# adaLN mLSTM block followed by a top-two mixture-of-experts feed-forward layer

A Trainium2 kernel in raw Bass, and a series of changes to it. Each change is traced through the code, then its result is given.

The kernel takes a batch row by row, and each engine's `body` runs a turn of N expert steps for row b while row `m1` = b + 1 finishes its mLSTM part and row `m2` = b + 2 starts it. In each step the tensor engine makes the up product, the scalar engine applies Relu, the vector engine multiplies by the gate, and the result is split into `hg_hi` and `hg_lo` for the down product LAG steps later. The `hg_lo` subtraction is shared between the Pool engine, which takes the steps in `POOL_STEPS`, and the vector engine. Four `hg` slots rotate by step number, PSUM banks hold the partial results, and explicit semaphores with running counts order every exchange between engines.

## The inputs

The reference program's inputs, by name, type and shape:

~~~text
L0_attn_x: float32 [8, 512, 128]
L0_attn_norm_w: float32 [128]
L0_attn_Wq: float32 [64, 128]
L0_attn_Wk: float32 [64, 128]
L0_attn_Wv: float32 [64, 128]
L0_attn_wi_w: float32 [1, 128]
L0_attn_wi_b: float32 [1]
L0_attn_wf_w: float32 [1, 128]
L0_attn_wf_b: float32 [1]
L0_attn_Wo: float32 [64, 128]
L0_attn_bo: float32 [64]
L0_attn_Wout: float32 [128, 64]
L0_ffn_Wr: float32 [128, 8]
L0_ffn_br: float32 [8]
L0_ffn_W1: float32 [8, 128, 256]
L0_ffn_b1: float32 [8, 256]
L0_ffn_W2: float32 [8, 256, 128]
L0_ffn_b2: float32 [8, 128]
L0_c: float32 [8, 128]
L0_wmod: float32 [128, 768]
~~~

## The kernel

This version passes the check below. Parts that the changes do not touch are left out, as marked.

~~~python
import concourse.bass as bass
from concourse import mybir
from contextlib import ExitStack
def adaln_mlstm_moe_kernel(
    nc: bass.Bass,
    x_in: bass.AP,
    norm_w: bass.AP,
    Wq: bass.AP,
    Wk: bass.AP,
    Wv: bass.AP,
    wi_w: bass.AP,
    wi_b: bass.AP,
    wf_w: bass.AP,
    wf_b: bass.AP,
    Wo: bass.AP,
    bo: bass.AP,
    Wout: bass.AP,
    Wr: bass.AP,
    br: bass.AP,
    W1: bass.AP,
    b1: bass.AP,
    W2: bass.AP,
# ... lines 23 to 26 left out
):
# ... lines 28 to 30 left out
    ALU = mybir.AluOpType
    ACT = mybir.ActivationFunctionType
    P = 128
    B, T, D = x_in.shape
    DH = Wq.shape[0]
    E = Wr.shape[1]
    FF = W1.shape[2]
    NT = T // P
    NU = FF // P
    N = E * NU
    LAG = 3
    NMOD = wmod.shape[1] // D
    LN_EPS, RMS_EPS = 1e-5, 1e-6
    SCALE = float(DH) ** -0.5
    FAR = 1e30
    NZ = DH + 2
    NVO = NZ + DH
    NS = DH + 1
    LO = 32
    GK = LO + E
    R_C, R_B1, R_WI, R_WF, R_NORM, R_END = 0, B, B + E * NU, B + E * NU + 1, B + E * NU + 2, B + E * NU + 3
    WIDTH = [T - P * j for j in range(NT)]
    START = [sum(WIDTH[:j]) for j in range(NT)]
    NW = sum(WIDTH)
    CONSTS = 8 + E
    POOL_STEPS = (1, 8, 9, 10, 11, 12, 13, 14, 15)
    ctx = ExitStack()
    with ctx:
        def sb(name, shape, dt=fp32):
            return ctx.enter_context(nc.sbuf_tensor(name, shape, dt))
        def sem(name):
            return ctx.enter_context(nc.semaphore(name))
        ident = sb("ident", [P, P])
        ones = sb("ones", [P, P])
        tri = sb("tri", [P, P])
        far = sb("far", [P, P])
# ... lines 67 to 104 left out
        stats = [sb(f"stats{k}", [P, NT, 6]) for k in range(2)]
        mv = [sb(f"mv{k}", [P, NT, 2]) for k in range(2)]
        var_eps = [sb(f"var_eps{k}", [P, NT]) for k in range(2)]
        rstd = [sb(f"rstd{k}", [P, NT]) for k in range(2)]
        xn = [sb(f"xn{k}", [P, NT, D]) for k in range(2)]
        hT = sb("hT", [D, T])
        sq = sb("sq", [D, T])
        ms_eps = sb("ms_eps", [P, NT])
        rms = sb("rms", [P, NT])
        rms2 = sb("rms2", [P, NT])
        rms_inv = sb("rms_inv", [P, NT])
        kk = sb("kk", [2 * DH, T], fp32r)
        qq = sb("qq", [2 * DH, T], fp32r)
# ... lines 118 to 149 left out
        bank = [ctx.enter_context(nc.psum_tensor(f"bank{k}", [P, 512], fp32)) for k in range(8)]
# ... lines 151 to 187 left out
        s_rs = [sem(f"s_rs{k}") for k in range(2)]
        s_xc = [sem(f"s_xc{k}") for k in range(2)]
        s_xn = [sem(f"s_xn{k}") for k in range(2)]
        s_xT = sem("s_xT")
        s_hT = sem("s_hT")
        s_sq = sem("s_sq")
        s_qk = sem("s_qk")
        s_qkT = sem("s_qkT")
        s_kqlo = sem("s_kqlo")
        s_qz = sem("s_qz")
        s_ms = sem("s_ms")
        s_mse = sem("s_mse")
        s_rms = sem("s_rms")
# ... lines 201 to 254 left out
        def vzo(j, start, stop):
            o = j % 2 * NVO
            return (bA, bB)[j // 2][:, o + start:o + stop]
# ... lines 258 to 260 left out
        def row(ap, b):
            return ap[:, bass.ds(b * T, T)]
        def bcast(ap, n):
            return ap.unsqueeze(2).to_broadcast([ap.shape[0], ap.shape[1], n])
        def wait_apart(eng, of, value):
            value = eng.to_reg(value)
            eng.wait_ge(s_const, CONSTS)
            eng.wait_ge(of, value)
        def los(n, by_pool):
            return sum(1 for m in range(n + 1) if (m % N in POOL_STEPS) == by_pool)
        def last_turns(body):
            body(B - 3, True, True, False, lambda n: True)
            body(B - 2, True, False, False, lambda n: True)
            body(B - 1, False, False, False, lambda n: n < N)
        @block.sync
        def _(sp):
            def load_x(b, n, of):
                sp.dma_start(x_all[:, b * T:(b + n) * T].rearrange("p (j d) -> p j d", j=n * NT),
                             x_v[b:b + n].rearrange("b p j d -> p b j d").rearrange("p b j d -> p (b j) d")).then_inc(of, 16)
            sp.dma_start(small_rows[R_C:R_C + B, :], c_in).then_inc(s_small, 16)
            sp.dma_start(small_rows[R_B1:R_WI, :], b1.rearrange("e (u f) -> (e u) f", f=P)).then_inc(s_small, 16)
            sp.dma_start(small_rows[R_WI:R_WF, :], wi_w).then_inc(s_small, 16)
            load_x(0, 1, s_x0)
            sp.dma_start(wout_raw[:, :], Wout).then_inc(s_wqko, 16)
            sp.dma_start(wmod_sb[:, :], wmod).then_inc(s_wmod, 16)
            load_x(1, 1, s_x_row1)
            sp.dma_start(wr_sb[:, :], Wr).then_inc(s_bc, 16)
            sp.dma_start(zb_bc[:, 0:1], wi_b.partition_broadcast(P)).then_inc(s_bc, 16)
            sp.dma_start(zb_bc[:, 1:2], wf_b.partition_broadcast(P)).then_inc(s_bc, 16)
            sp.dma_start(bo_bc[:, :], bo.partition_broadcast(P)).then_inc(s_bc, 16)
            sp.dma_start(br_bc[:, :], br.partition_broadcast(P)).then_inc(s_bc, 16)
            sp.dma_start(w1_raw[:, :, :], W1.rearrange("e h f -> h e f")).then_inc(s_w1, 16)
            sp.dma_start(w2_raw[:, :, :, :].rearrange("f e u h -> f (e u) h"),
                         W2.rearrange("e (u f) h -> f (e u) h", f=P)).then_inc(s_w2, 16)
            sp.dma_start(b2_raw[0:E, :], b2).then_inc(s_b2, 16)
            sp.dma_start(b2_raw[LO:LO + E, :], b2).then_inc(s_b2, 16)
            load_x(2, B - 2, s_x_rest)
            with sp.Fori(0, B) as b:
                sp.wait_ge(s_o, b + 1)
                sp.dma_start(out_v[bass.ds(b, 1)].rearrange("b p j d -> p (b j) d"),
                             row(x_all, b).rearrange("p (j d) -> p j d", j=NT)).then_inc(s_out, 16)
            sp.wait_ge(s_out, 16 * B)
        @block.gpsimd
        def _(pool):
            g = nc.gpsimd
            pool.dma_start(vo_raw[0:DH, :], Wv).then_inc(s_wvo, 16)
            pool.dma_start(vo_raw[DH:2 * DH, :], Wo).then_inc(s_wvo, 16)
            g.memset(ident[:, :], 0.0).then_inc(s_pool, 1)
            g.memset(tri[:, :], 1.0).then_inc(s_pool, 1)
            g.memset(far[:, :], 0.0).then_inc(s_pool, 1)
# ... lines 311 to 313 left out
            g.affine_select(out=ident[:, :], in_=ident[:, :], compare_op=ALU.not_equal, fill=1.0, base=0,
                            pattern=[[-1, P]], channel_multiplier=1).then_inc(s_const, 1)
            g.memset(ones[:, :], 1.0).then_inc(s_const, 1)
            g.memset(mean_col[:, :], 1.0 / D).then_inc(s_const, 1)
            g.memset(neg_row[:, :], -3e38).then_inc(s_const, 1)
# ... lines 319 to 324 left out
            pool.wait_ge(s_const, CONSTS)
            def norm(k, b, first=False):
                wait_apart(pool, s_mv[k], b + 1)
                g.tensor_scalar(var_eps[k][:, :], mv[k][:, :, 1], LN_EPS, None, ALU.add).then_inc(s_ve[k], 1)
                if k == 0 and not first:
                    wait_apart(pool, s_xT, b)
                g.tensor_tensor(xn[k][:, :, :], row(x_all, b).rearrange("p (j d) -> p j d", j=NT),
                                bcast(mv[k][:, :, 0], D), ALU.subtract).then_inc(s_xc[k], 1)
                pool.wait_ge(s_ve[k], b + 1)
                g.tensor_tensor(rstd[k][:, :], var_eps[k][:, :], minus_half[:, :], ALU.pow).then_inc(s_rs[k], 1)
                pool.wait_ge(s_xc[k], b + 1)
                wait_apart(pool, s_rs[k], b + 1)
                g.tensor_tensor(xn[k][:, :, :], xn[k][:, :, :], bcast(rstd[k][:, :], D), ALU.mult).then_inc(s_xn[k], 1)
            def body(b, end, start, ahead, live):
                m1, m2 = b + 1, b + 2
                for t in range(LAG, N + LAG):
                    if t == 7 and end:
                        norm(1, m1)
                    if t == 8 and start:
                        pool.wait_ge(s_mse, m2 + 1)
                        g.tensor_tensor(rms[:, :], ms_eps[:, :], minus_half[:, :], ALU.pow).then_inc(s_rms, 1)
                    if t == 5 and ahead:
                        norm(0, b + 3)
                    if t == 10 and end:
                        pool.wait_ge(s_h2, m1 + 1)
                        pool.wait_ge(s_h2hi, m1 + 1)
                        g.tensor_tensor(row(h2_lo, m1), h2T[:, :], row(h2_hi, m1).bitcast(fp32), ALU.subtract).then_inc(s_h2lo, 1)
                    if live(t - 1) and (t - 1) % N in POOL_STEPS:
                        k = (t - 1) % 4
                        pool.wait_ge(s_hghi, b * N + t)
                        g.tensor_tensor(hg_lo[k][:, :], hg[k][:, :], hg_hi[k][:, :].bitcast(fp32), ALU.subtract).then_inc(s_lo_pool, 1)
            norm(0, 0, first=True)
            g.memset(sel, 0.0).then_inc(s_sel0, 1)
            pool.wait_ge(s_sel0, 1)
# ... lines 359 to 372 left out
            last_turns(body)
        @block.scalar
        def _(act):
            a = nc.scalar
            act.dma_start(small_rows[R_WF:R_NORM, :], wf_w).then_inc(s_small, 16)
            act.dma_start(small_rows[R_NORM:R_END, :], norm_w.rearrange("(a n) -> a n", a=1)).then_inc(s_small, 16)
            act.dma_start(qk_raw[0:DH, :], Wq).then_inc(s_wqko, 16)
            act.dma_start(qk_raw[DH:2 * DH, :], Wk).then_inc(s_wqko, 16)
            act.wait_ge(s_cols, 1)
            a.activation(tanh_c[:, :], cols[:, R_C:R_C + B], ACT.Tanh, scale=0.5).then_inc(s_tanhc, 1)
            act.wait_ge(s_mods, 1)
            def weights(p, j):
                last = a.activation(ew[:, START[j]:START[j] + P], mb[:, j, :], ACT.Exp, bias=a_col[:, j:j + 1], scale=-1.0)
                if j < NT - 1:
                    last = a.activation(ew[:, START[j] + P:START[j] + WIDTH[j]], bB[:, P * (j + 1):T],
                                        ACT.Exp, bias=a_col[:, j:j + 1], scale=-1.0)
                last.then_inc(s_E, 1)
            def body(b, end, start, ahead, live, weights_hi=False):
                m1, m2 = b + 1, b + 2
                for t in range(LAG, N + LAG):
                    if live(t):
                        n = t % N
                        act.wait_ge(s_up, b * N + (t + 1))
                        a.activation(hid[n % 4][:, :], up_bank[n % 2][:, :], ACT.Relu,
                                     bias=cols[:, R_B1 + n:R_B1 + n + 1]).then_inc(s_hid, 1)
                    if t == 10 and end:
                        a.activation(row(h2_hi, m1), bC[:, :], ACT.Identity, bias=mods[:, 3, bass.ds(m1, 1)],
                                     scale=mods[:, 4, bass.ds(m1, 1)]).then_inc(s_h2hi, 1)
                    if t == N - 1 and end:
                        act.wait_ge(s_gT, m1 + 1)
                        a.activation(row(gateT, m1)[0:E, :], gate_bank[0][0:E, :], ACT.Copy).then_inc(s_ghi, 1)
                    if t == 7 and start:
                        act.wait_ge(s_qk, m2 + 1)
                        a.activation(kk[DH:2 * DH, :], bB[DH:2 * DH, :], ACT.Copy)
                        a.activation(qq[0:DH, :], bB[0:DH, :], ACT.Copy).then_inc(s_qkT, 1)
                    if live(t - 1):
                        k = (t - 1) % 4
                        act.wait_ge(s_hg, b * N + t)
                        a.activation(hg_hi[k][:, :], hg[k][:, :], ACT.Copy).then_inc(s_hghi, 1)
                    if weights_hi and t == 7:
                        act.wait_ge(s_w1, 16)
                        a.activation(w1_hi[:, :, :], w1_raw[:, :, :], ACT.Copy).then_inc(s_whi, 1)
                        act.wait_ge(s_w2, 16)
                        a.activation(w2_hi[:, :, :, :], w2_raw[:, :, :, :], ACT.Copy).then_inc(s_whi, 1)
                    if t == 4 and end:
                        act.wait_ge(s_hhT, m1 + 1)
                        a.activation(hhT[:, :], bB[0:DH, :], ACT.Copy).then_inc(s_hhc, 1)
                    if t == 5 and start:
                        act.wait_ge(s_xT, m2 + 1)
                        a.activation(hT[:, :], bA[:, :], ACT.Identity, bias=mods[:, 0, bass.ds(m2, 1)],
                                     scale=mods[:, 1, bass.ds(m2, 1)]).then_inc(s_hT, 1)
                    if t == 6 and start:
                        a.activation(sq[:, :], bA[:, :], ACT.Square, bias=mods[:, 0, bass.ds(m2, 1)],
                                     scale=mods[:, 1, bass.ds(m2, 1)]).then_inc(s_sq, 1)
                    if t == 9 and end:
                        act.wait_ge(s_x2T, m1 + 1)
                        a.activation(h2T[:, :], bC[:, :], ACT.Identity, bias=mods[:, 3, bass.ds(m1, 1)],
                                     scale=mods[:, 4, bass.ds(m1, 1)]).then_inc(s_h2, 1)
                    if t == 10 and start:
                        act.wait_ge(s_zo, m2 + 1)
                        a.activation(th[:, :, :], zo[:, :, :], ACT.Tanh, scale=0.5).then_inc(s_th, 1)
                    if t == 12 and end:
                        act.wait_ge(s_td, m1 + 1)
                        a.activation(top_e2[:, :], top_d[:, :], ACT.Exp).then_inc(s_te, 1)
                    if start and t in (14, 15, 16):
                        if t == 14:
                            act.wait_ge(s_mask, m2 + 1)
                        if t == 16:
                            weights(m2, 3)
                        weights(m2, t - 14)
                if live(N - 1):
                    act.wait_ge(s_dn, b * N + N)
                    a.activation(y_sb[:, :], y_bank[:, :], ACT.Copy, scale=mods[:, 5, bass.ds(b, 1)]).then_inc(s_ysb, 1)
            body(-2, False, True, True, lambda n: False, weights_hi=True)
            body(-1, True, True, True, lambda n: n >= N)
# ... lines 448 to 451 left out
        def _(dve):
            v = nc.vector
            def norm_stats(k, b):
                for j in range(NT):
                    last = v.bn_stats(stats[k][:, j, :], x_all[:, bass.ds(b * T + j * P, P)])
                last.then_inc(s_st[k], 1)
            def norm_aggr(k, b):
                wait_apart(dve, s_st[k], b + 1)
                for j in range(NT):
                    last = v.bn_aggr(mv[k][:, j, :], stats[k][:, j, :])
                last.then_inc(s_mv[k], 1)
            dve.wait_ge(s_colsT, 1)
            v.tensor_copy(cols[:, :], bank[0][:, 0:R_END]).then_inc(s_cols, 1)
            dve.wait_ge(s_tanhc, 1)
            v.scalar_tensor_tensor(silu_c[:, :], tanh_c[:, :], 1.0, cols[:, R_C:R_C + B], ALU.add, ALU.mult).then_inc(s_silu, 1)
            dve.wait_ge(s_x0, 16)
            norm_stats(0, 0)
            norm_aggr(0, 0)
            dve.wait_ge(s_wT, 1)
            nw = cols[:, R_NORM:R_NORM + 1]
            v.tensor_scalar(wqk[:, :], bank[1][:, 0:2 * DH], nw, SCALE, ALU.mult, ALU.mult)
            v.tensor_scalar(wvzo[:, 0:DH], bank[2][:, 0:DH], nw, None, ALU.mult)
            v.tensor_scalar(wvzo[:, DH:NZ], cols[:, R_WI:R_WF + 1], nw, None, ALU.mult)
            v.tensor_scalar(wvzo[:, NZ:NVO], bank[2][:, DH:2 * DH], nw, None, ALU.mult)
            v.tensor_copy(woutT[:, :], bank[3][0:DH, 0:D]).then_inc(s_proj, 1)
            dve.wait_ge(s_mod, 1)
            md = bank[4][:, 0:NMOD * B].rearrange("p (m b) -> p m b", m=NMOD)
            for m in (3, 0):
                v.tensor_scalar(mods[:, m, :], md[:, m, :], 0.5, None, ALU.mult)
                last = v.tensor_scalar(mods[:, m + 1, :], md[:, m + 1, :], 0.5, 1.0, ALU.mult, ALU.add)
            last.then_inc(s_mods, 1)
            for n, m in enumerate((2, 5)):
                v.tensor_scalar(sign_g[:, n, :], md[:, m, :], 0.0, 1.0, ALU.is_ge, ALU.mult)
                v.tensor_scalar(mods[:, m, :], md[:, m, :], 0.5, 0.25, ALU.mult, ALU.max)
                last = v.tensor_scalar(mag_g[:, n, :], md[:, m, :], -0.5, 0.25, ALU.mult, ALU.max)
            last.then_inc(s_dve0, 1)
            dve.wait_ge(s_dve0, 1)
            v.tensor_scalar(sign_g[:, :, :], sign_g[:, :, :], 2.0, -1.0, ALU.mult, ALU.add)
            v.tensor_tensor(mag_g[:, 0, :], mag_g[:, 0, :], mods[:, 2, :], ALU.max)
            v.tensor_tensor(mag_g[:, 1, :], mag_g[:, 1, :], mods[:, 5, :], ALU.max).then_inc(s_dve0, 1)
            dve.wait_ge(s_dve0, 2)
            v.tensor_tensor(mods[:, 2, :], sign_g[:, 0, :], mag_g[:, 0, :], ALU.mult)
            v.tensor_tensor(mods[:, 5, :], sign_g[:, 1, :], mag_g[:, 1, :], ALU.mult).then_inc(s_dve0, 1)
            dve.wait_ge(s_const, CONSTS)
            def row_diag():
                dve.wait_ge(s_dve0, 3)
                v.tensor_tensor(diag_ga[:, :, :], ident[:, :].unsqueeze(1).to_broadcast([P, B, D]),
                                bcast(mods[:, 2, :], D), ALU.mult).then_inc(s_diag, 1)
            def row_weights():
                dve.wait_ge(s_gab, 2)
                for n in range(2):
                    v.scalar_tensor_tensor(wout_ga[:, 4 * n:4 * n + 4, :],
                                           bank[n][0:DH, :].rearrange("p (b d) -> p b d", b=4), 0.5,
                                           woutT[:, :].unsqueeze(1).to_broadcast([DH, 4, D]),
                                           ALU.mult, ALU.mult).then_inc(s_wga, 1)
            def b2_parts():
                dve.wait_ge(s_sel0, 3)
                v.tensor_copy(sel_r[:, :, :], sel).then_inc(s_sel, 1)
                v.memset(b2_hi[:, :].bitcast(fp32), 0.0)
                v.memset(b2_lo[:, :].bitcast(fp32), 0.0).then_inc(s_b2z, 1)
                dve.wait_ge(s_b2z, 1)
                dve.wait_ge(s_b2, 32)
                v.tensor_copy(b2_hi[0:E, :], b2_raw[0:E, :])
                v.tensor_copy(b2_hi[LO:LO + E, :], b2_raw[LO:LO + E, :]).then_inc(s_b2h, 1)
                dve.wait_ge(s_b2h, 1)
                v.tensor_tensor(b2_lo[0:E, :], b2_raw[0:E, :], b2_hi[0:E, :].bitcast(fp32), ALU.subtract).then_inc(s_b2l, 1)
            def scores_times_weights(m, j):
                src = (bC[:, 0:T], bA[:, 0:WIDTH[1]], bC[:, 0:WIDTH[2]], bA[:, WIDTH[1]:T])[j]
                dve.wait_ge(s_E, m * NT + (1, 2, 4, 3)[j])
                dve.wait_ge(s_S, m * NT + (1, 3, 4, 3)[j])
                w = ew[:, START[j]:START[j] + WIDTH[j]]
                v.tensor_tensor(w, w, src, ALU.mult).then_inc(s_P, 1)
            def body(b, end, start, ahead, live, first=False):
                m1, m2 = b + 1, b + 2
                def middle(t):
                    if end:
                        if t == 3:
                            dve.wait_ge(s_den, m1 * 2 + 2)
                            v.reciprocal(rden[:, :], den[:, :]).then_inc(s_rd, 1)
                        if t == 6:
                            wait_apart(dve, s_x1, m1 + 1)
                            norm_stats(1, m1)
                        if t == 11:
                            dve.wait_ge(s_lgp, m1 + 1)
                            v.tensor_tensor(lg[:, :, :], bC[:, 0:NT * E].rearrange("p (j e) -> p j e", j=NT),
                                            br_bc[:, :].unsqueeze(1).to_broadcast([P, NT, E]), ALU.add).then_inc(s_lg, 1)
                        if t == 12:
                            dve.wait_ge(s_mx, m1 + 1)
                            v.tensor_tensor(top_d[:, :], mx[:, :, 1], mx[:, :, 0], ALU.subtract).then_inc(s_td, 1)
                            for j in range(NT):
                                last = v.max_index(ix[:, j, :], mx[:, j, :], lg[:, j, :])
                            last.then_inc(s_ix, 1)
                        if t == 13:
                            dve.wait_ge(s_te, m1 + 1)
                            v.tensor_scalar(top_s[:, :], top_e2[:, :], 1.0, None, ALU.add).then_inc(s_ts, 1)
                            dve.wait_ge(s_ix, m1 + 1)
                            v.tensor_tensor(gate_a[:, :, :], iota_b, ix[:, :, 0:1].to_broadcast([P, NT, E]), ALU.is_equal)
                            v.tensor_tensor(gate_b[:, :, :], iota_b, ix[:, :, 1:2].to_broadcast([P, NT, E]), ALU.is_equal)
                    if start:
                        if t == 7:
                            dve.wait_ge(s_qkT, m2 + 1)
                            v.tensor_tensor(kk[0:DH, :], bB[DH:2 * DH, :], kk[DH:2 * DH, :].bitcast(fp32), ALU.subtract)
                            v.tensor_tensor(qq[DH:2 * DH, :], bB[0:DH, :], qq[0:DH, :].bitcast(fp32), ALU.subtract).then_inc(s_kqlo, 1)
                        if t == 8:
                            v.tensor_copy(qz[DH:2 * DH, :], qq[0:DH, :]).then_inc(s_qz, 1)
                        if t == 9:
                            dve.wait_ge(s_rms, m2 + 1)
                            v.tensor_tensor(rms2[:, :], rms[:, :], rms[:, :], ALU.mult).then_inc(s_rms2, 1)
                            v.reciprocal(rms_inv[:, :], rms[:, :])
                            v.tensor_copy(vs[:, :, DH], rms[:, :])
                    if ahead and t == 4:
                        norm_stats(0, b + 3)
                def after(t):
                    if end:
                        if t == 3:
                            dve.wait_ge(s_rd, m1 + 1)
                            v.tensor_tensor(hh[:, :, :], uh[:, :, :], bcast(rden[:, :], DH), ALU.mult).then_inc(s_hh, 1)
                        if t == 5:
                            dve.wait_ge(s_x1p, m1 + 1)
                            v.tensor_tensor(row(x_all, m1), row(x_all, m1), bC[:, :], ALU.add).then_inc(s_x1, 1)
                        if t == 6:
                            norm_aggr(1, m1)
# ... lines 574 to 581 left out
                    if end and t == 13:
                        dve.wait_ge(s_g1, m1 + 1)
                        v.tensor_tensor(top_g[:, 1, :], top_g[:, 0, :], top_e2[:, :], ALU.mult).then_inc(s_g2, 1)
                        v.tensor_tensor(gate_a[:, :, :], gate_a[:, :, :], bcast(top_g[:, 0, :], E), ALU.mult)
                        dve.wait_ge(s_g2, m1 + 1)
                        v.tensor_tensor(gate_b[:, :, :], gate_b[:, :, :], bcast(top_g[:, 1, :], E), ALU.mult).then_inc(s_gab2, 1)
                        dve.wait_ge(s_gab2, m1 + 1)
                        v.tensor_tensor(gates[:, :, :], gate_a[:, :, :], gate_b[:, :, :], ALU.add).then_inc(s_gates, 1)
                    if start:
                        if t == 7:
                            dve.wait_ge(s_ms, m2 + 1)
                            v.tensor_scalar(ms_eps[:, :], bA[:, 0:NT], RMS_EPS, None, ALU.add).then_inc(s_mse, 1)
                        if t == 9:
                            dve.wait_ge(s_vz, m2 + 1)
# ... lines 596 to 604 left out
                            wait_apart(dve, s_z, m2 + 1)
                            v.tensor_tensor_scan(zp[:, :], ones[:, 0:NT - 1], zg[:, 0:NT - 1, 1], 0.0, ALU.mult, ALU.add).then_inc(s_zp, 1)
                            dve.wait_ge(s_rms2, m2 + 1)
                            for h in range(2):
# ... lines 609 to 617 left out
                        if t == 13:
                            dve.wait_ge(s_Mb, m2 + 1)
                            v.tensor_tensor(mb[:, :, :], bB[:, :].rearrange("p (j t) -> p j t", j=NT),
                                            far[:, :].unsqueeze(1).to_broadcast([P, NT, P]), ALU.add).then_inc(s_mask, 1)
                        if t in (14, 15):
                            scores_times_weights(m2, t - 14)
# ... lines 624 to 630 left out
                for t in range(LAG, N + LAG):
                    if live(t):
                        n, k = t % N, t % 4
                        dve.wait_ge(s_gb, b * E + (t // NU + 1))
                        dve.wait_ge(s_hid, b * N + (t + 1))
                        v.tensor_tensor(hg[k][:, :], hid[k][:, :], gate_bank[n // NU % 2][:, :], ALU.mult).then_inc(s_hg, 1)
                    if t == N - 1 and end:
                        dve.wait_ge(s_ghi, m1 + 1)
                        v.tensor_tensor(row(gateT, m1)[LO:LO + E, :], gate_bank[0][0:E, :],
                                        row(gateT, m1)[0:E, :].bitcast(fp32), ALU.subtract).then_inc(s_glo, 1)
                    middle(t)
                    if live(t - 1) and (t - 1) % N not in POOL_STEPS:
                        k = (t - 1) % 4
                        dve.wait_ge(s_hghi, b * N + t)
                        v.tensor_tensor(hg_lo[k][:, :], hg[k][:, :], hg_hi[k][:, :].bitcast(fp32), ALU.subtract).then_inc(s_lo_dve, 1)
                    after(t)
                    if first and t == 6:
                        row_diag()
                    if first and t == 17:
                        row_weights()
                    if first and t == 10:
                        b2_parts()
                if start:
# ... lines 654 to 657 left out
                    dve.wait_ge(s_den, m2 * 2 + 1)
                    v.scalar_tensor_tensor(den[:, :], pv[:, :, DH], -1.0, den[:, :], ALU.mult, ALU.max).then_inc(s_den, 1)
                if live(N - 1):
                    dve.wait_ge(s_yT, b + 1)
                    v.tensor_tensor(row(x_all, b), row(x_all, b), bC[:, :], ALU.add).then_inc(s_o, 1)
            F0 = 8
            pv = bA[:, 0:NT * NS].rearrange("p (j n) -> p j n", j=NT)
# ... lines 665 to 671 left out
            with dve.Fori(0, B - 3) as b:
                body(b, True, True, True, lambda n: True)
            last_turns(body)
        @block.tensor
        def _(pe):
            t_ = nc.tensor
            pe.wait_ge(s_const, 3)
            pe.wait_ge(s_small, 80)
            t_.transpose(bank[0][:, 0:R_END], small_rows[:, :], ident[0:R_END, 0:R_END]).then_inc(s_colsT, 1)
            pe.wait_ge(s_wqko, 48)
            pe.wait_ge(s_wvo, 32)
            t_.transpose(bank[1][:, 0:2 * DH], qk_raw[:, :], ident[:, :])
            t_.transpose(bank[2][:, 0:2 * DH], vo_raw[:, :], ident[:, :])
            t_.transpose(bank[3][0:DH, 0:D], wout_raw[:, :], ident[:, :]).then_inc(s_wT, 1)
            pe.wait_ge(s_silu, 1)
            pe.wait_ge(s_wmod, 16)
            for m in range(NMOD):
                last = t_.matmul(bank[4][:, m * B:(m + 1) * B], wmod_sb[:, m * D:(m + 1) * D], silu_c[:, :], start=True, stop=True)
            last.then_inc(s_mod, 1)
            pe.wait_ge(s_proj, 1)
            pe.wait_ge(s_const, CONSTS)
            def row_weights(n):
                pe.wait_ge(s_diag, 1)
                t_.matmul(bank[n][:, :], ones[:, :], diag_ga[:, 4 * n:4 * n + 4, :].rearrange("p b d -> p (b d)"),
                          start=True, stop=True).then_inc(s_gab, 1)
            def scores(j, dst):
                t_.matmul(dst, kk[:, j * P:(j + 1) * P], qq[:, j * P:T], start=True, stop=False)
                t_.matmul(dst, kk[:, j * P:(j + 1) * P], qz[:, j * P:T], start=False, stop=True).then_inc(s_S, 1)
            def chain(b, end, start, t):
                m1, m2 = b + 1, b + 2
                if end:
                    if t == 4:
                        pe.wait_ge(s_rd, m1 + 1)
                        dg = diag_ga[:, :, :].rearrange("p b d -> p (b d)")[:, bass.ds(m1 * D, D)]
                        for j in range(NT):
                            t_.matmul(bC[:, j * P:(j + 1) * P], hT[:, j * P:(j + 1) * P], dg, start=j == 0, stop=False,
                                      skip_group_check=True)
                        wait_apart(pe, s_hh, m1 + 1)
                        for j in range(NT):
                            last = t_.transpose(bB[0:DH, j * P:(j + 1) * P], hh[:, j, :], ident[:, :])
                        last.then_inc(s_hhT, 1)
                    if t == 5:
                        wait_apart(pe, s_hhc, m1 + 1)
                        wg = wout_ga[:, :, :].rearrange("p b d -> p (b d)")[:, bass.ds(m1 * D, D)]
                        for j in range(NT):
                            last = t_.matmul(bC[:, j * P:(j + 1) * P], hhT[:, j * P:(j + 1) * P], wg, start=False, stop=j == NT - 1,
                                             skip_group_check=True)
                        last.then_inc(s_x1p, 1)
                if start:
# ... lines 721 to 727 left out
                    if t == 6:
                        pe.wait_ge(s_hT, m2 + 1)
                        t_.matmul(bB[:, :], wqk[:, :], hT[:, :], start=True, stop=True).then_inc(s_qk, 1)
                    if t == 7:
                        pe.wait_ge(s_sq, m2 + 1)
# ... lines 733 to 741 left out
                if start:
                    if t == 11:
# ... lines 744 to 746 left out
                        F = bA[:, F0:F0 + NT]
                        t_.matmul(F, tri[:, :], zg[:, :, 1], start=True, stop=False, skip_group_check=True)
                        pe.wait_ge(s_zp, m2 + 1)
                        t_.matmul(F[:, 1:NT], ones[:, :], zp[:, :], start=False, stop=True, skip_group_check=True).then_inc(s_F, 1)
                    if t == 12:
                        pe.wait_ge(s_a, m2 + 1)
# ... lines 753 to 759 left out
                    if t == 13:
                        pe.wait_ge(s_zo, m2 + 1)
                        pe.wait_ge(s_M, m2 + 1)
                        t_.matmul(bB[:, :], ones[0:1, :], m_row[0:1, :], start=True, stop=True).then_inc(s_Mb, 1)
                    if t == 14:
                        scores(1, bA[:, 0:WIDTH[1]])
# ... lines 766 to 770 left out
                        pe.wait_ge(s_P, m2 * NT + NT)
                        for q in range(NT):
                            for j in range(q + 1):
                                o = START[j] + (q - j) * P
                                last = t_.matmul(bA[:, q * NS:(q + 1) * NS], ew[:, o:o + P], vs[:, j, :], start=j == 0, stop=j == q)
                        last.then_inc(s_pv, 1)
            def keep_busy(n):
                for _ in range(n):
                    t_.matmul(bank[3][:, 0:P], ident[:, :], ones[:, :], start=True, stop=True)
            def body(b, end, start, ahead, live, first=False, opening=False):
                for t in range(LAG, N + LAG):
                    if first or opening and t < N - 1:
                        keep_busy(2)
                    if opening and t == 5:
                        pe.wait_ge(s_wga, 2)
                    if live(t):
                        n = t % N
                        e, u = divmod(n, NU)
# ... lines 789 to 799 left out
                        t_.matmul(dst, w_lo, hx, start=False, stop=False)
                        t_.matmul(dst, w_hi, hl, start=False, stop=True).then_inc(s_up, 1)
                    if t == (N - 2 if opening else N - 1) and end:
                        pe.wait_ge(s_gates, b + 2)
# ... lines 804 to 808 left out
                    if live(t - LAG):
# ... lines 810 to 812 left out
                        pe.wait_ge(s_hghi, b * N + (n + 1))
                        t_.matmul(y_bank[:, :], w_hi, hg_hi[k][:, :], start=n == 0, stop=False)
                        t_.matmul(y_bank[:, :], w_lo, hg_hi[k][:, :], start=False, stop=False)
                        if n == 0:
                            t_.matmul(y_bank[:, :], b2_hi[:, :], row(gateT, b), start=False, stop=False)
                            t_.matmul(y_bank[:, :], b2_lo[:, :], row(gateT, b), start=False, stop=False)
                        if n in POOL_STEPS:
                            pe.wait_ge(s_lo_pool, b * los(N - 1, True) + los(n, True))
                        else:
                            pe.wait_ge(s_lo_dve, b * los(N - 1, False) + los(n, False))
                        t_.matmul(y_bank[:, :], w_hi, hg_lo[k][:, :], start=False, stop=n == N - 1).then_inc(s_dn, 1)
                    if live(t) and t % NU == 0:
                        own, e = (b, t // NU) if t < N else (b + 1, t // NU - E)
                        if t == N:
                            wait_apart(pe, s_glo, own + 1)
                        elif not (opening and t < N + 3):
                            wait_apart(pe, s_hg, b * N + (t - 2))
                        t_.matmul(gate_bank[e % 2][:, :], sel_r[:, e, :], row(gateT, own), start=True, stop=True).then_inc(s_gb, 1)
# ... lines 831 to 858 left out
_INS = ["L0_attn_x", "L0_attn_norm_w", "L0_attn_Wq", "L0_attn_Wk", "L0_attn_Wv", "L0_attn_wi_w", "L0_attn_wi_b",
        "L0_attn_wf_w", "L0_attn_wf_b", "L0_attn_Wo", "L0_attn_bo", "L0_attn_Wout", "L0_ffn_Wr", "L0_ffn_br",
        "L0_ffn_W1", "L0_ffn_b1", "L0_ffn_W2", "L0_ffn_b2", "L0_c", "L0_wmod"]
def kernel(**inputs):
# ... lines 863 to 868 left out
    for name in _INS:
        a = _np.ascontiguousarray(inputs[name])
        arrays[f"in_{name}_dram"] = a
        args.append(nc.dram_tensor(f"in_{name}_dram", a.shape, _mybir.dt.from_np(a.dtype), kind="ExternalInput").ap())
    shape = inputs["L0_attn_x"].shape
    args.append(nc.dram_tensor("out_0_dram", shape, _mybir.dt.float32, kind="ExternalOutput").ap())
# ... lines 875 to 878 left out
~~~

## The check

Each version is built for the chip and then run in the instruction-level simulator with its race detector on. The run must end, and the outputs must be finite and agree with the reference within bounds. A version can fail by a data race (a PSUM bank conflict among them), a semaphore race, a deadlock, NaN or inf, wrong values, a read of memory that it has not written, or a refusal by the build. The simulator fills memory that was never written with NaN and refuses most reads of bytes that still belong to an earlier tile.

## Change 1, to the kernel above

~~~diff
--- before.py
+++ after.py
@@ -108,6 +108,7 @@
         rstd = [sb(f"rstd{k}", [P, NT]) for k in range(2)]
         xn = [sb(f"xn{k}", [P, NT, D]) for k in range(2)]
         hT = sb("hT", [D, T])
+        h_ga = sb("h_ga", [D, T])
         sq = sb("sq", [D, T])
         ms_eps = sb("ms_eps", [P, NT])
         rms = sb("rms", [P, NT])
@@ -191,6 +192,7 @@
         s_xT = sem("s_xT")
         s_hT = sem("s_hT")
         s_sq = sem("s_sq")
+        s_hga = sem("s_hga")
         s_qk = sem("s_qk")
         s_qkT = sem("s_qkT")
         s_kqlo = sem("s_kqlo")
@@ -381,6 +383,7 @@
             act.wait_ge(s_cols, 1)
             a.activation(tanh_c[:, :], cols[:, R_C:R_C + B], ACT.Tanh, scale=0.5).then_inc(s_tanhc, 1)
             act.wait_ge(s_mods, 1)
+            act.wait_ge(s_dve0, 3)
             def weights(p, j):
                 last = a.activation(ew[:, START[j]:START[j] + P], mb[:, j, :], ACT.Exp, bias=a_col[:, j:j + 1], scale=-1.0)
                 if j < NT - 1:
@@ -424,6 +427,8 @@
                     if t == 6 and start:
                         a.activation(sq[:, :], bA[:, :], ACT.Square, bias=mods[:, 0, bass.ds(m2, 1)],
                                      scale=mods[:, 1, bass.ds(m2, 1)]).then_inc(s_sq, 1)
+                    if t == 8 and start:
+                        a.activation(h_ga[:, :], hT[:, :], ACT.Copy, scale=mods[:, 2, bass.ds(m2, 1)]).then_inc(s_hga, 1)
                     if t == 9 and end:
                         act.wait_ge(s_x2T, m1 + 1)
                         a.activation(h2T[:, :], bC[:, :], ACT.Identity, bias=mods[:, 3, bass.ds(m1, 1)],
@@ -701,11 +706,11 @@
                 m1, m2 = b + 1, b + 2
                 if end:
                     if t == 4:
+                        pe.wait_ge(s_hga, m1 + 1)
                         pe.wait_ge(s_rd, m1 + 1)
-                        dg = diag_ga[:, :, :].rearrange("p b d -> p (b d)")[:, bass.ds(m1 * D, D)]
                         for j in range(NT):
-                            t_.matmul(bC[:, j * P:(j + 1) * P], hT[:, j * P:(j + 1) * P], dg, start=j == 0, stop=False,
-                                      skip_group_check=True)
+                            t_.matmul(bC[:, j * P:(j + 1) * P], h_ga[:, j * P:(j + 1) * P], ident[:, :], start=j == 0, stop=False,
+                                      is_transpose=True, skip_group_check=True)
                         wait_apart(pe, s_hh, m1 + 1)
                         for j in range(NT):
                             last = t_.transpose(bB[0:DH, j * P:(j + 1) * P], hh[:, j, :], ident[:, :])
~~~

The scalar engine now writes `h_ga`, a copy of `hT` scaled by `mods[:, 2]`, and the tensor engine transposes it into `bC` in place of the `diag_ga` matmuls. Two things are to be checked: whether each write of `h_ga` falls after the previous row's reads and before its own under `s_hga`, and whether the later `hhT` matmuls add onto the transposed values in `bC`.

The scalar engine writes row `m2` of `h_ga` at t == 8; the tensor engine reads row `m1` at t == 4 of the same turn. Before the write the scalar engine passes `act.wait_ge(s_hhT, m1 + 1)`. That count comes from the last `hh` transpose, issued after the `h_ga` transposes, and matmuls complete in program order, so the old row is free. Row r raises `s_hga` to r + 1, which `pe.wait_ge(s_hga, m1 + 1)` asks for. The sources are ready too: the `s_qk` wait at t == 7 follows a matmul that waited on `s_hT`, and `act.wait_ge(s_dve0, 3)` covers `mods[:, 2]`.

In `bC` only j == 0 has `start` set, which clears the written-bits of the whole bank. The page "PSUM — Partial Sum Buffer" of the Trainium skill says that an fp32 transpose sets the bits of its outputs. Blocks 1 to 3 meet clear bits and overwrite. The `hhT` matmuls, all `start=False`, then meet set bits in every column and add.

Verdict: it passes the check.

Result: the version passed the check.

## Change 2, to the kernel above

~~~diff
--- before.py
+++ after.py
@@ -53,7 +53,8 @@
     START = [sum(WIDTH[:j]) for j in range(NT)]
     NW = sum(WIDTH)
     CONSTS = 8 + E
-    POOL_STEPS = (1, 8, 9, 10, 11, 12, 13, 14, 15)
+    POOL_STEPS = (1, 2, 8, 9, 10, 11, 12, 13, 14, 15)
+    LAST_STEPS = (1, 2, 4, 6, 8, 10, 12)
     ctx = ExitStack()
     with ctx:
         def sb(name, shape, dt=fp32):
@@ -108,6 +109,7 @@
         rstd = [sb(f"rstd{k}", [P, NT]) for k in range(2)]
         xn = [sb(f"xn{k}", [P, NT, D]) for k in range(2)]
         hT = sb("hT", [D, T])
+        h_ga = sb("h_ga", [D, T])
         sq = sb("sq", [D, T])
         ms_eps = sb("ms_eps", [P, NT])
         rms = sb("rms", [P, NT])
@@ -191,6 +193,7 @@
         s_xT = sem("s_xT")
         s_hT = sem("s_hT")
         s_sq = sem("s_sq")
+        s_hga = sem("s_hga")
         s_qk = sem("s_qk")
         s_qkT = sem("s_qkT")
         s_kqlo = sem("s_kqlo")
@@ -266,8 +269,10 @@
             value = eng.to_reg(value)
             eng.wait_ge(s_const, CONSTS)
             eng.wait_ge(of, value)
-        def los(n, by_pool):
-            return sum(1 for m in range(n + 1) if (m % N in POOL_STEPS) == by_pool)
+        def pool_steps(live):
+            return POOL_STEPS if live(N) else LAST_STEPS
+        def los(n, by_pool, steps=POOL_STEPS):
+            return sum(1 for m in range(n + 1) if (m % N in steps) == by_pool)
         def last_turns(body):
             body(B - 3, True, True, False, lambda n: True)
             body(B - 2, True, False, False, lambda n: True)
@@ -349,7 +354,7 @@
                         pool.wait_ge(s_h2, m1 + 1)
                         pool.wait_ge(s_h2hi, m1 + 1)
                         g.tensor_tensor(row(h2_lo, m1), h2T[:, :], row(h2_hi, m1).bitcast(fp32), ALU.subtract).then_inc(s_h2lo, 1)
-                    if live(t - 1) and (t - 1) % N in POOL_STEPS:
+                    if live(t - 1) and (t - 1) % N in pool_steps(live):
                         k = (t - 1) % 4
                         pool.wait_ge(s_hghi, b * N + t)
                         g.tensor_tensor(hg_lo[k][:, :], hg[k][:, :], hg_hi[k][:, :].bitcast(fp32), ALU.subtract).then_inc(s_lo_pool, 1)
@@ -381,6 +386,7 @@
             act.wait_ge(s_cols, 1)
             a.activation(tanh_c[:, :], cols[:, R_C:R_C + B], ACT.Tanh, scale=0.5).then_inc(s_tanhc, 1)
             act.wait_ge(s_mods, 1)
+            act.wait_ge(s_dve0, 3)
             def weights(p, j):
                 last = a.activation(ew[:, START[j]:START[j] + P], mb[:, j, :], ACT.Exp, bias=a_col[:, j:j + 1], scale=-1.0)
                 if j < NT - 1:
@@ -424,6 +430,8 @@
                     if t == 6 and start:
                         a.activation(sq[:, :], bA[:, :], ACT.Square, bias=mods[:, 0, bass.ds(m2, 1)],
                                      scale=mods[:, 1, bass.ds(m2, 1)]).then_inc(s_sq, 1)
+                    if t == 8 and start:
+                        a.activation(h_ga[:, :], hT[:, :], ACT.Copy, scale=mods[:, 2, bass.ds(m2, 1)]).then_inc(s_hga, 1)
                     if t == 9 and end:
                         act.wait_ge(s_x2T, m1 + 1)
                         a.activation(h2T[:, :], bC[:, :], ACT.Identity, bias=mods[:, 3, bass.ds(m1, 1)],
@@ -639,7 +647,7 @@
                         v.tensor_tensor(row(gateT, m1)[LO:LO + E, :], gate_bank[0][0:E, :],
                                         row(gateT, m1)[0:E, :].bitcast(fp32), ALU.subtract).then_inc(s_glo, 1)
                     middle(t)
-                    if live(t - 1) and (t - 1) % N not in POOL_STEPS:
+                    if live(t - 1) and (t - 1) % N not in pool_steps(live):
                         k = (t - 1) % 4
                         dve.wait_ge(s_hghi, b * N + t)
                         v.tensor_tensor(hg_lo[k][:, :], hg[k][:, :], hg_hi[k][:, :].bitcast(fp32), ALU.subtract).then_inc(s_lo_dve, 1)
@@ -779,7 +787,7 @@
                     t_.matmul(bank[3][:, 0:P], ident[:, :], ones[:, :], start=True, stop=True)
             def body(b, end, start, ahead, live, first=False, opening=False):
                 for t in range(LAG, N + LAG):
-                    if first or opening and t < N - 1:
+                    if first and t > LAG or opening and t < N - 1:
                         keep_busy(2)
                     if opening and t == 5:
                         pe.wait_ge(s_wga, 2)
@@ -816,10 +824,10 @@
                         if n == 0:
                             t_.matmul(y_bank[:, :], b2_hi[:, :], row(gateT, b), start=False, stop=False)
                             t_.matmul(y_bank[:, :], b2_lo[:, :], row(gateT, b), start=False, stop=False)
-                        if n in POOL_STEPS:
-                            pe.wait_ge(s_lo_pool, b * los(N - 1, True) + los(n, True))
+                        if n in pool_steps(live):
+                            pe.wait_ge(s_lo_pool, b * los(N - 1, True) + los(n, True, pool_steps(live)))
                         else:
-                            pe.wait_ge(s_lo_dve, b * los(N - 1, False) + los(n, False))
+                            pe.wait_ge(s_lo_dve, b * los(N - 1, False) + los(n, False, pool_steps(live)))
                         t_.matmul(y_bank[:, :], w_hi, hg_lo[k][:, :], start=False, stop=n == N - 1).then_inc(s_dn, 1)
                     if live(t) and t % NU == 0:
                         own, e = (b, t // NU) if t < N else (b + 1, t // NU - E)
~~~

The change adds step 2 to `POOL_STEPS`, gives the last row `LAST_STEPS`, adds a scaled copy `h_ga`, and skips `keep_busy` at the first step. Two things are to be checked: whether all three engines assign every step alike so that the `s_lo_pool` and `s_lo_dve` counts match, and whether the `h_ga` copy reads `hT` and `mods[:, 2]` only after they are written.

Pool and vector handle step t - 1, the tensor engine step t - LAG, and all three test `pool_steps(live)`. Only the turn with `lambda n: n < N` selects `LAST_STEPS` for live steps. Steps 0 and 1 of that row are written one turn earlier under `POOL_STEPS`, but both lists hold 1 and lack 0. Each earlier row gives 10 Pool counts, which `los(N - 1, True)` returns, and the last gives 7; the vector counts are N - 10 and N - 7. Every wait therefore names the writer. A slot's reuse at step s follows `s_hghi`, hence `s_up` of step s, issued after the down matmuls of step s - 4; the Trainium skill, "TensorE: Matmul & The Clock Gate", states that matmuls complete in program order.

The `h_ga` copy stands at t == 8, behind `act.wait_ge(s_qk, m2 + 1)` at t == 7, and that matmul waited on `s_hT`. `act.wait_ge(s_dve0, 3)` precedes all turns; the third count follows the `mods[:, 2, :]` write on the vector queue. The t == 4 matmuls still read `hT` and `dg`.

Verdict: it passes the check.

Result: the version passed the check.

## Change 3, on top of change 1

~~~diff
--- before.py
+++ after.py
@@ -54,6 +54,7 @@
     NW = sum(WIDTH)
     CONSTS = 8 + E
     POOL_STEPS = (1, 8, 9, 10, 11, 12, 13, 14, 15)
+    LAST_STEPS = (1, 4, 6, 8, 10, 12)
     ctx = ExitStack()
     with ctx:
         def sb(name, shape, dt=fp32):
@@ -268,8 +269,10 @@
             value = eng.to_reg(value)
             eng.wait_ge(s_const, CONSTS)
             eng.wait_ge(of, value)
-        def los(n, by_pool):
-            return sum(1 for m in range(n + 1) if (m % N in POOL_STEPS) == by_pool)
+        def pool_steps(live):
+            return POOL_STEPS if live(N) else LAST_STEPS
+        def los(n, by_pool, steps=POOL_STEPS):
+            return sum(1 for m in range(n + 1) if (m % N in steps) == by_pool)
         def last_turns(body):
             body(B - 3, True, True, False, lambda n: True)
             body(B - 2, True, False, False, lambda n: True)
@@ -283,8 +286,8 @@
             sp.dma_start(small_rows[R_B1:R_WI, :], b1.rearrange("e (u f) -> (e u) f", f=P)).then_inc(s_small, 16)
             sp.dma_start(small_rows[R_WI:R_WF, :], wi_w).then_inc(s_small, 16)
             load_x(0, 1, s_x0)
+            sp.dma_start(qk_raw[DH:2 * DH, :], Wk).then_inc(s_wqko, 16)
             sp.dma_start(wout_raw[:, :], Wout).then_inc(s_wqko, 16)
-            sp.dma_start(wmod_sb[:, :], wmod).then_inc(s_wmod, 16)
             load_x(1, 1, s_x_row1)
             sp.dma_start(wr_sb[:, :], Wr).then_inc(s_bc, 16)
             sp.dma_start(zb_bc[:, 0:1], wi_b.partition_broadcast(P)).then_inc(s_bc, 16)
@@ -351,7 +354,7 @@
                         pool.wait_ge(s_h2, m1 + 1)
                         pool.wait_ge(s_h2hi, m1 + 1)
                         g.tensor_tensor(row(h2_lo, m1), h2T[:, :], row(h2_hi, m1).bitcast(fp32), ALU.subtract).then_inc(s_h2lo, 1)
-                    if live(t - 1) and (t - 1) % N in POOL_STEPS:
+                    if live(t - 1) and (t - 1) % N in pool_steps(live):
                         k = (t - 1) % 4
                         pool.wait_ge(s_hghi, b * N + t)
                         g.tensor_tensor(hg_lo[k][:, :], hg[k][:, :], hg_hi[k][:, :].bitcast(fp32), ALU.subtract).then_inc(s_lo_pool, 1)
@@ -378,8 +381,8 @@
             a = nc.scalar
             act.dma_start(small_rows[R_WF:R_NORM, :], wf_w).then_inc(s_small, 16)
             act.dma_start(small_rows[R_NORM:R_END, :], norm_w.rearrange("(a n) -> a n", a=1)).then_inc(s_small, 16)
+            act.dma_start(wmod_sb[:, :], wmod).then_inc(s_wmod, 16)
             act.dma_start(qk_raw[0:DH, :], Wq).then_inc(s_wqko, 16)
-            act.dma_start(qk_raw[DH:2 * DH, :], Wk).then_inc(s_wqko, 16)
             act.wait_ge(s_cols, 1)
             a.activation(tanh_c[:, :], cols[:, R_C:R_C + B], ACT.Tanh, scale=0.5).then_inc(s_tanhc, 1)
             act.wait_ge(s_mods, 1)
@@ -472,6 +475,12 @@
             dve.wait_ge(s_x0, 16)
             norm_stats(0, 0)
             norm_aggr(0, 0)
+            dve.wait_ge(s_mod, 1)
+            md = bank[4][:, 0:NMOD * B].rearrange("p (m b) -> p m b", m=NMOD)
+            for m in (3, 0):
+                v.tensor_scalar(mods[:, m, :], md[:, m, :], 0.5, None, ALU.mult)
+                last = v.tensor_scalar(mods[:, m + 1, :], md[:, m + 1, :], 0.5, 1.0, ALU.mult, ALU.add)
+            last.then_inc(s_mods, 1)
             dve.wait_ge(s_wT, 1)
             nw = cols[:, R_NORM:R_NORM + 1]
             v.tensor_scalar(wqk[:, :], bank[1][:, 0:2 * DH], nw, SCALE, ALU.mult, ALU.mult)
@@ -479,12 +488,6 @@
             v.tensor_scalar(wvzo[:, DH:NZ], cols[:, R_WI:R_WF + 1], nw, None, ALU.mult)
             v.tensor_scalar(wvzo[:, NZ:NVO], bank[2][:, DH:2 * DH], nw, None, ALU.mult)
             v.tensor_copy(woutT[:, :], bank[3][0:DH, 0:D]).then_inc(s_proj, 1)
-            dve.wait_ge(s_mod, 1)
-            md = bank[4][:, 0:NMOD * B].rearrange("p (m b) -> p m b", m=NMOD)
-            for m in (3, 0):
-                v.tensor_scalar(mods[:, m, :], md[:, m, :], 0.5, None, ALU.mult)
-                last = v.tensor_scalar(mods[:, m + 1, :], md[:, m + 1, :], 0.5, 1.0, ALU.mult, ALU.add)
-            last.then_inc(s_mods, 1)
             for n, m in enumerate((2, 5)):
                 v.tensor_scalar(sign_g[:, n, :], md[:, m, :], 0.0, 1.0, ALU.is_ge, ALU.mult)
                 v.tensor_scalar(mods[:, m, :], md[:, m, :], 0.5, 0.25, ALU.mult, ALU.max)
@@ -644,7 +647,7 @@
                         v.tensor_tensor(row(gateT, m1)[LO:LO + E, :], gate_bank[0][0:E, :],
                                         row(gateT, m1)[0:E, :].bitcast(fp32), ALU.subtract).then_inc(s_glo, 1)
                     middle(t)
-                    if live(t - 1) and (t - 1) % N not in POOL_STEPS:
+                    if live(t - 1) and (t - 1) % N not in pool_steps(live):
                         k = (t - 1) % 4
                         dve.wait_ge(s_hghi, b * N + t)
                         v.tensor_tensor(hg_lo[k][:, :], hg[k][:, :], hg_hi[k][:, :].bitcast(fp32), ALU.subtract).then_inc(s_lo_dve, 1)
@@ -680,19 +683,22 @@
         @block.tensor
         def _(pe):
             t_ = nc.tensor
+            def keep_busy(n):
+                for _ in range(n):
+                    t_.matmul(bank[3][:, 0:P], ident[:, :], ones[:, :], start=True, stop=True)
             pe.wait_ge(s_const, 3)
             pe.wait_ge(s_small, 80)
             t_.transpose(bank[0][:, 0:R_END], small_rows[:, :], ident[0:R_END, 0:R_END]).then_inc(s_colsT, 1)
+            pe.wait_ge(s_silu, 1)
+            pe.wait_ge(s_wmod, 16)
+            for m in range(NMOD):
+                last = t_.matmul(bank[4][:, m * B:(m + 1) * B], wmod_sb[:, m * D:(m + 1) * D], silu_c[:, :], start=True, stop=True)
+            last.then_inc(s_mod, 1)
             pe.wait_ge(s_wqko, 48)
             pe.wait_ge(s_wvo, 32)
             t_.transpose(bank[1][:, 0:2 * DH], qk_raw[:, :], ident[:, :])
             t_.transpose(bank[2][:, 0:2 * DH], vo_raw[:, :], ident[:, :])
             t_.transpose(bank[3][0:DH, 0:D], wout_raw[:, :], ident[:, :]).then_inc(s_wT, 1)
-            pe.wait_ge(s_silu, 1)
-            pe.wait_ge(s_wmod, 16)
-            for m in range(NMOD):
-                last = t_.matmul(bank[4][:, m * B:(m + 1) * B], wmod_sb[:, m * D:(m + 1) * D], silu_c[:, :], start=True, stop=True)
-            last.then_inc(s_mod, 1)
             pe.wait_ge(s_proj, 1)
             pe.wait_ge(s_const, CONSTS)
             def row_weights(n):
~~~

The change gives the last row `LAST_STEPS`, swaps the queues of the `Wk` and `wmod` loads, moves the modulation work ahead of the weight transposes, and adds an earlier `keep_busy` definition. Two things are to be checked: whether the setup waits on `s_silu`, `s_mod`, `s_wT` and `s_proj` can all be met in the new order, and whether every `hg_lo` step has exactly one writer.

The tensor engine raises `s_colsT` first, which leads through `s_cols` and `s_tanhc` to `s_silu`. The moved matmuls need `s_silu` and the scalar queue's `wmod` load, then raise `s_mod`. The vector engine waits on `s_mod` before `s_wT`; the tensor engine waits on `s_proj` after raising `s_wT`. The setup can finish.

Pool and vector both test `pool_steps(live)`, so each step has one writer. The tensor engine still tests `POOL_STEPS`. In the last row step 4 is in `LAST_STEPS`: Pool writes `hg_lo[0]` and raises `s_lo_pool`. `POOL_STEPS` lacks 4, so the reader asks `s_lo_dve` for the earlier rows plus 4, meaning steps 0, 2, 3 and 4. The vector engine's fourth count of that row comes from step 5, which fills `hg_lo[1]`.

The matmul can thus read `hg_lo[0]` with nothing ordering Pool's write before it. At step 13 the reader would also ask Pool for 7 counts where the row gives 6, but step 4 comes first.

Verdict: it fails with a data race.

Result: the version failed with a data race.

~~~text
RaceCondition: Single-core race (core 0)
READ(hg_lo0) without proper synchronization with prior op WRITE(hg_lo0) which is Pool instruction #177, but this READ is only synchronized with Pool instructions through #176.
Prior Instruction I-376 :  PL TensorTensor wait:S[s_hghi]>=117 out=[dt.float32r@hg_lo0_set:[[512, 128], [1, 512]]] in=[dt.float32@hg0_set:[[512, 128], [1, 512]], dt.float32@hg_hi0_set:[[512, 128], [1, 512]]] op=AluOpType.subtract  update:S[s_lo_pool]++1
Current Instruction I-3022 :  PE Matmult wait:S[s_lo_dve]>=53 out=[dt.float32@bank4_set:[[512, 128], [1, 512]]] in=[dt.float32r@hg_lo0_set:[[512, 128], [1, 512]], dt.float32r@w2_hi_set+512:[[2048, 128], [1, 128]]] start_tensor_calc=False stop_tensor_calc=False tile_size=(128, 128) tile_position=(0, 0)  update:S[s_dn]++1
~~~

## Change 4, on top of change 2

~~~diff
--- before.py
+++ after.py
@@ -53,8 +53,8 @@
     START = [sum(WIDTH[:j]) for j in range(NT)]
     NW = sum(WIDTH)
     CONSTS = 8 + E
-    POOL_STEPS = (1, 2, 8, 9, 10, 11, 12, 13, 14, 15)
-    LAST_STEPS = (1, 2, 4, 6, 8, 10, 12)
+    POOL_STEPS = (1, 8, 9, 10, 11, 12, 13, 14, 15)
+    LAST_STEPS = (1, 4, 6, 8, 10, 12)
     ctx = ExitStack()
     with ctx:
         def sb(name, shape, dt=fp32):
@@ -683,6 +683,9 @@
         @block.tensor
         def _(pe):
             t_ = nc.tensor
+            def keep_busy(n):
+                for _ in range(n):
+                    t_.matmul(bank[3][:, 0:P], ident[:, :], ones[:, :], start=True, stop=True)
             pe.wait_ge(s_const, 3)
             pe.wait_ge(s_small, 80)
             t_.transpose(bank[0][:, 0:R_END], small_rows[:, :], ident[0:R_END, 0:R_END]).then_inc(s_colsT, 1)
@@ -709,11 +712,11 @@
                 m1, m2 = b + 1, b + 2
                 if end:
                     if t == 4:
+                        pe.wait_ge(s_hga, m1 + 1)
                         pe.wait_ge(s_rd, m1 + 1)
-                        dg = diag_ga[:, :, :].rearrange("p b d -> p (b d)")[:, bass.ds(m1 * D, D)]
                         for j in range(NT):
-                            t_.matmul(bC[:, j * P:(j + 1) * P], hT[:, j * P:(j + 1) * P], dg, start=j == 0, stop=False,
-                                      skip_group_check=True)
+                            t_.matmul(bC[:, j * P:(j + 1) * P], h_ga[:, j * P:(j + 1) * P], ident[:, :], start=j == 0, stop=False,
+                                      is_transpose=True, skip_group_check=True)
                         wait_apart(pe, s_hh, m1 + 1)
                         for j in range(NT):
                             last = t_.transpose(bB[0:DH, j * P:(j + 1) * P], hh[:, j, :], ident[:, :])
@@ -782,12 +785,9 @@
                                 o = START[j] + (q - j) * P
                                 last = t_.matmul(bA[:, q * NS:(q + 1) * NS], ew[:, o:o + P], vs[:, j, :], start=j == 0, stop=j == q)
                         last.then_inc(s_pv, 1)
-            def keep_busy(n):
-                for _ in range(n):
-                    t_.matmul(bank[3][:, 0:P], ident[:, :], ones[:, :], start=True, stop=True)
             def body(b, end, start, ahead, live, first=False, opening=False):
                 for t in range(LAG, N + LAG):
-                    if first and t > LAG or opening and t < N - 1:
+                    if first and t > 3 or opening and t < N - 1:
                         keep_busy(2)
                     if opening and t == 5:
                         pe.wait_ge(s_wga, 2)
~~~

The change drops step 2 from both step lists, has the tensor engine transpose `h_ga` into `bC` after waiting on `s_hga`, moves `keep_busy` earlier, and writes its threshold as 3. Two things are to be checked: whether `bC` holds the transposed `h_ga` plus the `hhT` products, and whether each `h_ga` write is ordered after the previous row's reads of it.

Four transposes at t == 4 fill the four P-wide blocks of `bC`, 512 fp32 columns or one 2 KiB bank. Only j == 0 has `start` set, and it clears the written-bits of all four blocks. By the Trainium skill's "PSUM — Partial Sum Buffer" an fp32 transpose sets the bits of its outputs; blocks 1 to 3 meet clear bits and overwrite. The `hh` transposes go to `bB`. The `hhT` matmuls at t == 5 have `start=False`, meet set bits and add. The copy scales feature d by `mods[:, 2]`, so each block holds the product that `dg` formed.

Row `m2` is written to `h_ga` at t == 8, after the scalar engine's `s_hhT` wait for `m1` at t == 4. The transposes of row `m1` complete before the one that raises `s_hhT`. Row r gives `s_hga` the value r + 1 that its reader awaits.

The shorter lists reach all three engines through `pool_steps(live)` and still agree on steps 0 and 1. LAG is 3, so `t > 3` changes nothing.

Verdict: it passes the check.

Result: the version passed the check.

## Change 5, on top of change 4

~~~diff
--- before.py
+++ after.py
@@ -53,8 +53,8 @@
     START = [sum(WIDTH[:j]) for j in range(NT)]
     NW = sum(WIDTH)
     CONSTS = 8 + E
-    POOL_STEPS = (1, 8, 9, 10, 11, 12, 13, 14, 15)
-    LAST_STEPS = (1, 4, 6, 8, 10, 12)
+    POOL_STEPS = (1, 2, 8, 9, 10, 11, 12, 13, 14, 15)
+    LAST_STEPS = (1, 2, 4, 6, 8, 10, 12)
     ctx = ExitStack()
     with ctx:
         def sb(name, shape, dt=fp32):
@@ -286,8 +286,8 @@
             sp.dma_start(small_rows[R_B1:R_WI, :], b1.rearrange("e (u f) -> (e u) f", f=P)).then_inc(s_small, 16)
             sp.dma_start(small_rows[R_WI:R_WF, :], wi_w).then_inc(s_small, 16)
             load_x(0, 1, s_x0)
+            sp.dma_start(qk_raw[DH:2 * DH, :], Wk).then_inc(s_wqko, 16)
             sp.dma_start(wout_raw[:, :], Wout).then_inc(s_wqko, 16)
-            sp.dma_start(wmod_sb[:, :], wmod).then_inc(s_wmod, 16)
             load_x(1, 1, s_x_row1)
             sp.dma_start(wr_sb[:, :], Wr).then_inc(s_bc, 16)
             sp.dma_start(zb_bc[:, 0:1], wi_b.partition_broadcast(P)).then_inc(s_bc, 16)
@@ -381,8 +381,8 @@
             a = nc.scalar
             act.dma_start(small_rows[R_WF:R_NORM, :], wf_w).then_inc(s_small, 16)
             act.dma_start(small_rows[R_NORM:R_END, :], norm_w.rearrange("(a n) -> a n", a=1)).then_inc(s_small, 16)
+            act.dma_start(wmod_sb[:, :], wmod).then_inc(s_wmod, 16)
             act.dma_start(qk_raw[0:DH, :], Wq).then_inc(s_wqko, 16)
-            act.dma_start(qk_raw[DH:2 * DH, :], Wk).then_inc(s_wqko, 16)
             act.wait_ge(s_cols, 1)
             a.activation(tanh_c[:, :], cols[:, R_C:R_C + B], ACT.Tanh, scale=0.5).then_inc(s_tanhc, 1)
             act.wait_ge(s_mods, 1)
@@ -683,9 +683,6 @@
         @block.tensor
         def _(pe):
             t_ = nc.tensor
-            def keep_busy(n):
-                for _ in range(n):
-                    t_.matmul(bank[3][:, 0:P], ident[:, :], ones[:, :], start=True, stop=True)
             pe.wait_ge(s_const, 3)
             pe.wait_ge(s_small, 80)
             t_.transpose(bank[0][:, 0:R_END], small_rows[:, :], ident[0:R_END, 0:R_END]).then_inc(s_colsT, 1)
@@ -785,9 +782,12 @@
                                 o = START[j] + (q - j) * P
                                 last = t_.matmul(bA[:, q * NS:(q + 1) * NS], ew[:, o:o + P], vs[:, j, :], start=j == 0, stop=j == q)
                         last.then_inc(s_pv, 1)
+            def keep_busy(n):
+                for _ in range(n):
+                    t_.matmul(bank[3][:, 0:P], ident[:, :], ones[:, :], start=True, stop=True)
             def body(b, end, start, ahead, live, first=False, opening=False):
                 for t in range(LAG, N + LAG):
-                    if first and t > 3 or opening and t < N - 1:
+                    if first and t > LAG or opening and t < N - 1:
                         keep_busy(2)
                     if opening and t == 5:
                         pe.wait_ge(s_wga, 2)
~~~

The change restores step 2 to both step lists, swaps the queues of the `Wk` and `wmod` loads, moves `keep_busy` back, and writes its threshold as `LAG`. Two things are to be checked: whether the waits on `s_wqko` and `s_wmod` still cover every load they guard, and whether the `s_lo_pool` and `s_lo_dve` counts match the writers of `hg_lo` in every row.

Three loads raise `s_wqko`: `Wk` and `Wout` on the sync queue and `Wq` on the scalar queue, 16 each. `pe.wait_ge(s_wqko, 48)` asks for the full sum, so all three have landed whatever their order. `wmod` alone raises `s_wmod`, and `pe.wait_ge(s_wmod, 16)` asks for its full count. The scalar engine issues its loads ahead of `act.wait_ge(s_cols, 1)`, so no wait holds them back.

Pool, vector and tensor engines all test `pool_steps(live)`. A full row gives 10 Pool and N - 10 vector counts, the last row 7 and N - 7. Steps 0 and 1 of the last row are written a turn early under `POOL_STEPS`, and both lists give 1 to Pool and 0 to vector. Step 2, now in both lists, is written at t == 3 of its own row's turn. For last-row step 4 the reader asks Pool for `b * 10` plus 3, for steps 1, 2 and 4, and Pool's write of step 4 is exactly that count.

LAG is 3, so the threshold keeps its value, and `keep_busy` is defined ahead of `body`, which calls it.

Verdict: it passes the check.

Result: the version passed the check.
